# A change to a kernel

A Trainium2 kernel in raw Bass. Each change is traced through the code before it is run; then its result is given, and at the end why.

## The inputs

From the reference program:

~~~python
kernel_name = 'mk_gnn_ffn_d1_gnn_r32_f92a8b'
_drawn_inputs = setup_inputs
def setup_inputs(seed: int=0):
    np.random.seed(seed)
    _w = jnp.asarray
    def _rec_inputs():
        import jax
        import jax.numpy as jnp
        _gk = jax.random.key(seed)
        x = -0.0003019 + 1 * jax.random.normal(jax.random.fold_in(_gk, 1), (10000, 1024), jnp.float32)
        src = jax.random.randint(jax.random.fold_in(_gk, 2), (5000,), 0, 10000, jnp.int32)
        dst = jnp.minimum((10000 * jax.random.uniform(jax.random.fold_in(_gk, 3), (5000,)) ** 2.0).astype(jnp.int32), 9999)
        _o = jnp.argsort(dst, stable=True)
        src = src[_o]
        dst = dst[_o]
        return (x, src, dst)
    x, src, dst = _rec_inputs()
    def _L0_gnn_setup():
        import jax, jax.numpy as jnp
        import numpy as np
        N = 625
        E = 10000
        D_IN = 1024
        D_OUT = 1024
        key = jax.random.key(seed)
        k1, k2, k3, k4 = jax.random.split(key, 4)
        x = jax.random.normal(k1, (N, D_IN), dtype=jnp.float32)
        edge_index = jax.random.randint(k2, (2, E), 0, N, dtype=jnp.int64)
        W = jax.random.normal(k3, (D_OUT, D_IN), dtype=jnp.float32) * (1.0 / np.sqrt(D_IN))
        b = jax.random.normal(k4, (D_OUT,), dtype=jnp.float32) * 0.01
        return {'x': x, 'edge_index': edge_index, 'W': W, 'b': b}
    _L0_gnn_all = _L0_gnn_setup()
    _L0_gnn_in = {k: v for k, v in _L0_gnn_all.items() if k in ('W', 'b')}
    del _L0_gnn_all
    def _L0_ffn_setup():
        import jax, jax.numpy as jnp
        import numpy as np
        B, S, D = (8, 128, 1024)
        E, R, K = (6, 16, 2)
        key = jax.random.key(seed)
        ks = jax.random.split(key, 9)
        sc = 0.02
        return {'x': jax.random.normal(ks[0], (B, S, D), jnp.float32), 'base_W': jax.random.normal(ks[1], (D, D), jnp.float32) * sc, 'base_b': jax.random.normal(ks[2], (D,), jnp.float32) * sc, 'shared_A': jax.random.normal(ks[3], (R, D), jnp.float32) * sc, 'shared_B': jax.random.normal(ks[4], (D, R), jnp.float32) * sc, 'routed_A': jax.random.normal(ks[5], (E, R, D), jnp.float32) * sc, 'routed_B': jax.random.normal(ks[6], (E, D, R), jnp.float32) * sc, 'router_W': jax.random.normal(ks[7], (E, D), jnp.float32) * sc, 'router_b': jax.random.normal(ks[8], (E,), jnp.float32) * sc}
    _L0_ffn_all = _L0_ffn_setup()
    _L0_ffn_in = {k: v for k, v in _L0_ffn_all.items() if k in ('base_W', 'base_b', 'shared_A', 'shared_B', 'routed_A', 'routed_B', 'router_W', 'router_b')}
    del _L0_ffn_all
    return {'x': x, 'src': src, 'dst': dst, 'L0_gnn_W': _L0_gnn_in['W'], 'L0_gnn_b': _L0_gnn_in['b'], 'L0_ffn_base_W': _L0_ffn_in['base_W'], 'L0_ffn_base_b': _L0_ffn_in['base_b'], 'L0_ffn_shared_A': _L0_ffn_in['shared_A'], 'L0_ffn_shared_B': _L0_ffn_in['shared_B'], 'L0_ffn_routed_A': _L0_ffn_in['routed_A'], 'L0_ffn_routed_B': _L0_ffn_in['routed_B'], 'L0_ffn_router_W': _L0_ffn_in['router_W'], 'L0_ffn_router_b': _L0_ffn_in['router_b']}
def setup_inputs(seed=0):
    import zlib
    import numpy as np
    out = dict(_drawn_inputs(seed))
    spreads = {}
    factors = {'L0_gnn_b': 7.577,
     'L0_ffn_base_b': 4.218,
     'L0_ffn_router_W': 7.87,
     'L0_ffn_router_b': 200.0}
    for name, (base, spread) in spreads.items():
        noise = np.random.default_rng([zlib.crc32(name.encode()), seed]).standard_normal(out[name].shape)
        drawn = base * np.exp(spread * noise) if base else spread * noise
        out[name] = jnp.asarray(drawn.astype(out[name].dtype))
    for name, factor in factors.items():
        out[name] = (out[name] * factor).astype(out[name].dtype)
    return out
~~~

## The kernel

This version passes the check below. Parts that the changes do not touch are left out, as marked.

~~~python
from contextlib import ExitStack
import concourse.bass as bass
from concourse import mybir
F32 = mybir.dt.float32
F32R = mybir.dt.float32r
BF16 = mybir.dt.bfloat16
I32 = mybir.dt.int32
U32 = mybir.dt.uint32
ALU = mybir.AluOpType
ACT = mybir.ActivationFunctionType
AX = mybir.AxisListType
P = 128
N = 10000
D = 1024
E = 5000
TILES = -(-N // P)
NPAD = TILES * P
CHUNKS = -(-E // P)
EPAD = CHUNKS * P
KB = D // P
HALF = 512
EXPERTS, RANK, TOPK = 6, 16, 2
ROUTED = RANK
LOGITS = RANK * (EXPERTS + 1)
HCOLS = LOGITS + EXPERTS
KLOW = LOGITS + 1
LN_EPS = 1e-5
GATE_EPS = 1e-6
GROUP = HALF // TILES
GROUPS = -(-CHUNKS // GROUP)
SPILLW = D + 1
FAR = 20000
class Chain:
    def __init__(self, sem, per):
        self.sem, self.per, self.tile, self.at = sem, per, 0, 0
    def start(self, tile):
        self.tile, self.at = tile, 0
    def link(self, eng, ins):
        self.at += 1
        ins.then_inc(self.sem, 1)
        eng.wait_ge(self.sem, self.tile * self.per + self.at)
    def end(self):
        assert self.at == self.per, (self.at, self.per)
class Step:
    def __init__(self, k, q):
        self.k, self.q, self.i = k, q, 2 * k + q
    def has(self, a):
        return not isinstance(self.i, int) or 0 <= self.i + a < TILES
    def tile(self, a):
        return self.i + a
    def par(self, a):
        return (self.q + a) % 2
    def half(self, a):
        return self.k + (self.q + a) // 2
def pipeline(eng, body, first, last):
    a, b = 2, TILES - 2
    b -= (b - a) % 2
    for i in range(first, a):
        body(Step(i // 2, i % 2))
    with eng.Fori(a // 2, b // 2) as k:
        body(Step(k, 0))
        body(Step(k, 1))
    for i in range(b, last + 1):
        body(Step(i // 2, i % 2))
def gnn_ffn(nc, x, src, dst, w_t, b, base_t, a_t, b_low, router_b, out, deg_dram, spill_dram):
    with ExitStack() as ctx:
        def sem(name):
            return ctx.enter_context(nc.semaphore(name))
        def bank(name):
            return ctx.enter_context(nc.psum_tensor(name, [P, HALF], F32))
# ... lines 71 to 73 left out
        def place(name, shape, dt, offset=None):
            n = size[dt]
            for s in shape[1:]:
                n *= s
            here = at[0] if offset is None else offset
            if offset is None:
                at[0] += -(-n // 32) * 32
            return nc.alloc_sbuf_tensor_at(name, shape, dt, offset=here), here
        def sb(name, shape, dt, offset=None):
            return place(name, shape, dt, offset)[0]
# ... lines 84 to 91 left out
        a_raw = sb("a_raw", [P, KB, HCOLS], F32, o)
        bl_hi = sb("bl_hi", [KLOW, D], F32R)
        bl_lo, o = place("bl_lo", [KLOW, D], F32R)
        bl_raw = sb("bl_raw", [KLOW, D], F32, o)
        shared_at = at[0]
        u_hi = sb("u_hi", [P, KB, P], F32R)
        u_lo = sb("u_lo", [P, KB, P], F32R)
        z_hi = sb("z_hi", [P, KB, P], F32R)
        z_lo = sb("z_lo", [P, KB, P], F32R)
        z = sb("z", [P, D], F32)
        y = [sb(f"y{q}", [P, D], F32) for q in range(2)]
        g_hi = sb("g_hi", [P, D], F32R)
        g_lo = sb("g_lo", [P, D], F32R)
        u = sb("u", [P, SPILLW], F32)
        xg = sb("xg", [P, D], F32)
        shared_end = at[0]
        xb = [sb(f"xb{q}", [P, D], F32) for q in range(2)]
        b_rows = sb("b_rows", [P, D], F32)
        ident = sb("ident", [P, P], F32)
        iota = sb("iota", [P, P], F32)
        sel = sb("sel", [P, P], F32R)
        rb_rows = sb("rb_rows", [P, EXPERTS], F32)
        before = sb("before", [P, EXPERTS, EXPERTS], F32)
        slot_row = sb("slot_row", [P, TILES], U32)
        slot_node = sb("slot_node", [P, TILES], F32)
        deg_col = sb("deg_col", [P, TILES], F32)
        tick = sb("tick", [P, 1], F32)
        tick_pool = sb("tick_pool", [P, 1], F32)
        row_now = sb("row_now", [P, 1], U32)
        neg_half = sb("neg_half", [P, 4], F32)
        pin = sb("pin", [P, 4], F32)
        pw = sb("pw", [P, 4], F32)
        st = sb("st", [P, 4, 6], F32)
        mv = sb("mv", [P, 2, 2], F32)
        scale = sb("scale", [P, 2], F32)
        shift = sb("shift", [P, 2], F32)
        dis = [sb(f"dis{q}", [P, 1], F32) for q in range(2)]
        ds = sb("ds", [P, 1], F32)
        sty = sb("sty", [P, 2, 6], F32)
        mvy = sb("mvy", [P, 2], F32)
        piny = sb("piny", [P, 1], F32)
        rstdy = sb("rstdy", [P, 1], F32)
        lg = sb("lg", [P, EXPERTS], F32)
        lg_max = sb("lg_max", [P, 1], F32)
        ex = sb("ex", [P, EXPERTS], F32)
        ex_sum = sb("ex_sum", [P, 1], F32)
        gate = sb("gate", [P, EXPERTS], F32)
        above = sb("above", [P, EXPERTS, EXPERTS], F32)
        tied = sb("tied", [P, EXPERTS, EXPERTS], F32)
        place_of = sb("place_of", [P, EXPERTS], F32)
        wt = sb("wt", [P, EXPERTS], F32)
        wt_sum = sb("wt_sum", [P, 1], F32)
        hs = sb("hs", [P, KLOW], F32)
        hs_hi = sb("hs_hi", [KLOW, P], F32R)
        hs_lo = sb("hs_lo", [KLOW, P], F32R)
# ... lines 147 to 181 left out
        ctx.enter_context(nc.sbuf_tensor("slab", [P, slab // 4 + 16], F32))
# ... lines 183 to 201 left out
        edge_chain = sem("edge_chain")
        row_copied, stats_ok, rstd_ok, scales_ok = (sem("row_copied"), sem("stats_ok"),
                                                    sem("rstd_ok"), sem("scales_ok"))
        g_ok, g_hi_ok, g_lo_ok, self_ok, self_full = (sem("g_ok"), sem("g_hi_ok"), sem("g_lo_ok"),
                                                      sem("self_ok"), sem("self_full"))
        sum_done, u_ok, ut_done, u_hi_ok, u_lo_ok = (sem("sum_done"), sem("u_ok"), sem("ut_done"),
                                                     sem("u_hi_ok"), sem("u_lo_ok"))
        prep_chain = sem("prep_chain")
# ... lines 210 to 227 left out
        spill_keys_done, spill_same_ok, spill_sum_done, spill_sum_ok = (
            sem("spill_keys_done"), sem("spill_same_ok"), sem("spill_sum_done"),
            sem("spill_sum_ok"))
        spill_added, spill_chain, spill_back, spill_pick = (
            sem("spill_added"), sem("spill_chain"), sem("spill_back"), sem("spill_pick"))
        def rows(t):
            return bass.ds(t * P, P)
        block = ctx.enter_context(nc.Block())
        @block.sync
        def _(sp):
            sp.dma_start(src_i[:], src.rearrange("(p c) -> p c", c=CHUNKS)).then_inc(edges_in, 16)
            sp.dma_start(dst_i[:], dst.rearrange("(p c) -> p c", c=CHUNKS)).then_inc(edges_in, 16)
            for k in range(KB):
                sp.dma_start(w_raw[:, k, :], w_t[k * P:(k + 1) * P, :]).then_inc(w_in[k], 16)
            for q in range(2):
                sp.dma_start(xb[q][:], x[q * P:(q + 1) * P, :]).then_inc(x_in[q], 16)
            sp.dma_start(b_rows[:], b.partition_broadcast(P)).then_inc(rows_in, 16)
            sp.dma_start(rb_rows[:], router_b.partition_broadcast(P)).then_inc(rows_in, 16)
            for k in range(KB):
                sp.dma_start(base_raw[:, k, :], base_t[k * P:(k + 1) * P, :]) \
                    .then_inc(base_in[k], 16)
            sp.dma_start(a_raw[:], a_t.rearrange("(k p) n -> p k n", p=P)).then_inc(a_in, 16)
            sp.dma_start(bl_raw[:], b_low).then_inc(bl_in, 16)
            sp.wait_ge(deg_ok, 1)
            sp.dma_start(deg_dram.rearrange("(t p) a -> t (p a)", p=P), deg_t[:]) \
                .then_inc(deg_stored, 16)
            def step(s):
                if s.has(-2):
                    sp.wait_ge(out_ok, 2 * (s.tile(-2) + 1))
                    sp.dma_start(out[rows(s.tile(-2)), :], y[s.par(-2)][:]).then_inc(out_stored, 16)
                if s.has(2):
                    sp.wait_ge(y_ok, 2 * (s.tile(0) + 1))
                    sp.dma_start(xb[s.par(2)][:], x[rows(s.tile(2)), :]) \
                        .then_inc(x_in[s.par(2)], 16)
            pipeline(sp, step, 0, TILES + 1)
            sp.wait_ge(deg_stored, 16)
            sp.wait_ge(out_stored, 16 * TILES)
        @block.gpsimd
        def _(pool):
            nc.gpsimd.memset(ident[:], 0.0).then_inc(zeroed, 1)
            nc.gpsimd.memset(low_b[:], 1.0).then_inc(zeroed, 1)
            nc.gpsimd.memset(before[:], 1.0).then_inc(zeroed, 1)
            nc.gpsimd.iota(iota_i[:], pattern=[[1, P]], base=0, channel_multiplier=0) \
                .then_inc(consts, 1)
            pool.wait_ge(zeroed, 3)
            nc.gpsimd.affine_select(out=ident[:], in_=ident[:], compare_op=ALU.not_equal, fill=1.0,
                                    base=0, pattern=[[-1, P]], channel_multiplier=1) \
                .then_inc(consts, 1)
            nc.gpsimd.affine_select(out=low_b[:], in_=low_b[:], compare_op=ALU.is_gt, fill=0.0,
                                    base=0, pattern=[[1, P]], channel_multiplier=-1) \
                .then_inc(consts, 1)
            nc.gpsimd.affine_select(out=before[:], in_=before[:], compare_op=ALU.is_gt, fill=0.0,
                                    base=0, pattern=[[1, EXPERTS], [-1, EXPERTS]],
                                    channel_multiplier=0).then_inc(consts, 1)
            nc.gpsimd.memset(ones_b[:], 1.0).then_inc(consts, 1)
            nc.gpsimd.memset(tick_pool[:], 1.0)
            nc.gpsimd.memset(ones[:], 1.0).then_inc(consts, 1)
            nc.gpsimd.memset(neg_half[:], -0.5).then_inc(consts, 1)
            nc.gpsimd.memset(pin[:], 1.0).then_inc(consts, 1)
            nc.gpsimd.memset(hs[:], 1.0).then_inc(consts, 1)
            for k in range(KB):
                pool.wait_ge(w_in[k], 16)
                pool.wait_ge(w_hi_ok, k + 1)
                nc.gpsimd.tensor_tensor(w_lo[:, k, :], w_raw[:, k, :], w_hi[:, k, :].bitcast(F32),
                                        ALU.subtract).then_inc(w_lo_ok, 1)
            for k in range(KB):
                pool.wait_ge(base_in[k], 16)
                pool.wait_ge(rest_hi_ok, k + 1)
                nc.gpsimd.tensor_tensor(base_lo[:, k, :], base_raw[:, k, :],
                                        base_hi[:, k, :].bitcast(F32), ALU.subtract) \
                    .then_inc(rest_lo_ok, 1)
            pool.wait_ge(a_in, 16)
            pool.wait_ge(bl_in, 16)
            pool.wait_ge(rest_hi_ok, KB + 2)
            nc.gpsimd.tensor_tensor(a_lo[:], a_raw[:], a_hi[:].bitcast(F32), ALU.subtract) \
                .then_inc(rest_lo_ok, 1)
            nc.gpsimd.tensor_tensor(bl_lo[:], bl_raw[:], bl_hi[:].bitcast(F32), ALU.subtract) \
                .then_inc(rest_lo_ok, 1)
            def gather(t):
                nc.gpsimd.tensor_copy(row_now[:], slot_row[:, bass.ds(t, 1)]).then_inc(row_copied, 1)
                nc.gpsimd.tensor_copy(pin[:, 2:3], deg_col[:, bass.ds(t, 1)]) \
                    .then_inc(row_copied, 1)
                pool.wait_ge(row_copied, 2 * (t + 1))
                nc.gpsimd.tensor_tensor(tick_pool[:], tick_pool[:], tick_pool[:], ALU.mult)
                nc.gpsimd.indirect_dma_start(
                    xg[:], None, x, bass.IndirectOffsetOnAxis(ap=row_now[:, 0:1], axis=0),
                    bounds_check=N - 1, oob_is_err=False).then_inc(rows_gathered, 16)
                nc.gpsimd.indirect_dma_start(
                    pin[:, 3:4], None, deg_dram,
                    bass.IndirectOffsetOnAxis(ap=row_now[:, 0:1], axis=0),
                    bounds_check=N - 1, oob_is_err=False).then_inc(degs_gathered, 16)
            pool.wait_ge(tables_ok, 1)
            pool.wait_ge(deg_stored, 16)
            spills = pool.value_load(spill_flag[0:1, 0:1], min_val=0, max_val=1)
            with pool.If(spills > 0):
                nc.gpsimd.iota(lane_i[:], pattern=[[0, 1]], base=0, channel_multiplier=1) \
                    .then_inc(spill_low_ok, 1)
                nc.gpsimd.memset(spill_low, 1.0).then_inc(spill_low_ok, 1)
                pool.wait_ge(spill_low_ok, 2)
                nc.gpsimd.affine_select(out=spill_low, in_=spill_low, compare_op=ALU.is_gt,
                                        fill=0.0, base=0, pattern=[[-1, P]],
                                        channel_multiplier=1).then_inc(spill_low_ok, 1)
                nc.gpsimd.memset(spill_ones, 1.0).then_inc(spill_low_ok, 1)
                pool.wait_ge(spill_keys_ok, 1)
                nc.gpsimd.memset(u[:], 0.0).then_inc(spill_zeroed, 1)
                nc.gpsimd.memset(xg[:], 0.0).then_inc(spill_zeroed, 1)
                pool.wait_ge(spill_zeroed, 2)
                with pool.Fori(0, TILES + 1) as t:
                    pool.dma_start(spill_dram[rows(t), :], u[:]).then_inc(spill_zero_ok, 16)
                pool.wait_ge(spill_zero_ok, 16 * (TILES + 1))
                pool.wait_ge(deg_stored, 16)
                with pool.Fori(0, CHUNKS) as c:
                    nc.gpsimd.tensor_copy(row_now[:], spill_row[:, bass.ds(c, 1)]) \
                        .then_inc(spill_copied, 1)
                    pool.wait_ge(spill_copied, c + 1)
                    nc.gpsimd.tensor_tensor(tick_pool[:], tick_pool[:], tick_pool[:], ALU.mult)
                    nc.gpsimd.indirect_dma_start(
                        xg[:], None, x, bass.IndirectOffsetOnAxis(ap=row_now[:, 0:1], axis=0),
                        bounds_check=N - 1, oob_is_err=False).then_inc(spill_in, 16)
                    nc.gpsimd.indirect_dma_start(
                        pin[:, 3:4], None, deg_dram,
                        bass.IndirectOffsetOnAxis(ap=row_now[:, 0:1], axis=0),
                        bounds_check=N - 1, oob_is_err=False).then_inc(spill_deg_in, 16)
                    pool.wait_ge(spill_deg_in, 16 * (c + 1))
                    pool.wait_ge(spill_var_ok, c + 1)
                    nc.gpsimd.tensor_tensor(pw[:], pin[:], neg_half[:], ALU.pow) \
                        .then_inc(spill_pow_ok, 1)
                    pool.wait_ge(spill_sum_ok, 2 * (c + 1))
                    nc.gpsimd.tensor_tensor(tick_pool[:], tick_pool[:], tick_pool[:], ALU.mult)
                    nc.gpsimd.indirect_dma_start(
                        spill_dram, bass.IndirectOffsetOnAxis(ap=target[:, 0:1], axis=0), u[:],
                        None, bounds_check=NPAD + P - 1, oob_is_err=True, compute_op=ALU.add) \
                        .then_inc(spill_added, 16)
                    pool.wait_ge(spill_added, 16 * (c + 1))
            nc.gpsimd.memset(xg[:], 0.0).then_inc(consts, 1)
            pool.wait_ge(consts, 10)
            gather(0)
            def step(s):
                if s.has(1):
                    n = s.tile(1)
                    pool.wait_ge(degs_gathered, 16 * (n + 1))
                    pool.wait_ge(stats_ok, n + 1)
                    if not (isinstance(n, int) and n == 0):
                        pool.wait_ge(scales_ok, n)
                        pool.wait_ge(sum_done, n)
                    nc.gpsimd.tensor_tensor(pw[:], pin[:], neg_half[:], ALU.pow) \
                        .then_inc(rstd_ok, 1)
                    pool.wait_ge(self_ok, 2 * (n + 1))
                    nc.gpsimd.tensor_tensor(tick_pool[:], tick_pool[:], tick_pool[:], ALU.mult)
                    with pool.If(spills > 0):
                        pool.dma_start(u[:], spill_dram[rows(n), :], accum_op=ALU.add) \
                            .then_inc(spill_back, 16)
                        pool.wait_ge(spill_back, 16 * (n + 1))
                    pool.sem_inc(self_full, 1)
                if s.has(2):
                    f = s.tile(2)
                    pool.wait_ge(g_hi_ok, f)
                    pool.wait_ge(g_lo_ok, 2 * f)
                    pool.wait_ge(rstd_ok, f)
                    gather(f)
                if s.has(0):
                    c = s.tile(0)
                    pool.wait_ge(ystats_ok, c + 1)
                    nc.gpsimd.tensor_tensor(rstdy[:], piny[:], neg_half[:, 0:1], ALU.pow) \
                        .then_inc(rstdy_ok, 1)
            pipeline(pool, step, -1, TILES - 1)
        @block.scalar
        def _(act):
            for k in range(KB):
                act.wait_ge(w_in[k], 16)
                nc.scalar.activation(w_hi[:, k, :], w_raw[:, k, :], ACT.Copy).then_inc(w_hi_ok, 1)
            for k in range(KB):
                act.wait_ge(base_in[k], 16)
                nc.scalar.activation(base_hi[:, k, :], base_raw[:, k, :], ACT.Copy) \
                    .then_inc(rest_hi_ok, 1)
            act.wait_ge(a_in, 16)
            nc.scalar.activation(a_hi[:], a_raw[:], ACT.Copy).then_inc(rest_hi_ok, 1)
            act.wait_ge(bl_in, 16)
            nc.scalar.activation(bl_hi[:], bl_raw[:], ACT.Copy).then_inc(rest_hi_ok, 1)
            def prepare(s):
                n = s.tile(1)
                first = isinstance(n, int) and n == 0
                act.wait_ge(scales_ok, n + 1)
                if not first:
                    act.wait_ge(ut_done, 2 * n)
                nc.scalar.activation(u[:, 0:D], xb[s.par(1)][:], ACT.Identity,
                                     bias=shift[:, 0:1], scale=scale[:, 0:1]).then_inc(self_ok, 1)
                nc.scalar.activation(u[:, D:D + 1], dis[s.par(1)][:], ACT.Copy) \
                    .then_inc(self_ok, 1)
                act.wait_ge(g_ok, n + 1)
                if not first:
                    act.wait_ge(sum_done, n)
                nc.scalar.activation(g_hi[:], xg[:], ACT.Copy).then_inc(g_hi_ok, 1)
            def step(s):
                if s.has(1):
                    prepare(s)
                if s.has(-1):
                    p = s.tile(-1)
                    for h in range(2):
                        act.wait_ge(zt_done, 2 * p + h + 1)
                        if h == 0 and s.has(-2):
                            act.wait_ge(second_done, 2 * p)
                        nc.scalar.activation(z_hi[:, 4 * h:4 * h + 4, :],
                                             bt[h][:].rearrange("p (k n) -> p k n", n=P),
                                             ACT.Copy).then_inc(z_hi_ok, 1)
                    act.wait_ge(logits_ok, p + 1)
                    nc.scalar.activation(ex[:], lg[:], ACT.Exp, accum_out=ex_sum[:]) \
                        .then_inc(exp_ok, 1)
                if s.has(1):
                    n = s.tile(1)
                    for h in range(2):
                        act.wait_ge(ut_done, 2 * n + h + 1)
                        if h == 0 and s.has(0):
                            act.wait_ge(first_done, 2 * n)
                        nc.scalar.activation(u_hi[:, 4 * h:4 * h + 4, :],
                                             bt[h][:].rearrange("p (k n) -> p k n", n=P),
                                             ACT.Copy).then_inc(u_hi_ok, 1)
                if s.has(-1):
                    p = s.tile(-1)
                    act.wait_ge(hst_done, p + 1)
                    nc.scalar.activation(hs_hi[:], bm[0:KLOW, 0:P], ACT.Copy).then_inc(hs_hi_ok, 1)
            pipeline(act, step, -1, TILES)
        @block.tensor
        def _(pe):
            pe.wait_ge(hot_ok, 1)
            pe.wait_ge(consts, 9)
            for c in range(CHUNKS):
                last = nc.tensor.matmul(bo[0][0:TILES, c:c + 1], hot_tile[:, c, :], ones_b[:],
                                        start=True, stop=True)
            last.then_inc(counts_done, 1)
            pe.wait_ge(hot_ok, 2)
            for c in range(CHUNKS):
                nc.tensor.matmul(bh[0:TILES, 0:P], hot_tile[:, c, :], hot_local[:, c, :],
# ... lines 461 to 485 left out
            pe.wait_ge(tables_ok, 1)
            spills = pe.value_load(spill_flag[0:1, 0:1], min_val=0, max_val=1)
            with pe.If(spills > 0):
                pe.wait_ge(spill_low_ok, 4)
                with pe.Fori(0, CHUNKS) as c:
                    pe.wait_ge(spill_diag_ok, c + 1)
                    nc.tensor.matmul(bm[:, 0:P], spill_ones, spill_diag, start=True, stop=True) \
# ... lines 493 to 500 left out
            def product(ps, hi, lo, m_hi, m_lo, n, ends):
                for k in range(KB):
                    nc.tensor.matmul(ps, hi[:, k, :], m_hi[:, k, n], start=(k == 0), stop=False)
                    nc.tensor.matmul(ps, hi[:, k, :], m_lo[:, k, n], start=False, stop=False)
                    last = nc.tensor.matmul(ps, lo[:, k, :], m_hi[:, k, n], start=False,
                                            stop=(ends and k == KB - 1))
                return last
            def transposes(of, done):
                for h in range(2):
                    for k in range(4):
                        last = nc.tensor.transpose(bt[h][:, k * P:(k + 1) * P],
                                                   of[:, (4 * h + k) * P:(4 * h + k + 1) * P],
                                                   ident[:])
                    last.then_inc(done, 1)
            def step(s):
                if s.has(0):
                    c = s.tile(0)
                    pe.wait_ge(u_hi_ok, 2 * (c + 1))
                    pe.wait_ge(u_lo_ok, 2 * (c + 1))
                    if not s.has(-1):
                        pe.wait_ge(w_hi_ok, KB)
                        pe.wait_ge(w_lo_ok, KB)
# ... lines 523 to 526 left out
                if s.has(-1):
                    p = s.tile(-1)
# ... lines 529 to 533 left out
                if s.has(-1):
                    p = s.tile(-1)
                    pe.wait_ge(z_hi_ok, 2 * (p + 1))
                    pe.wait_ge(z_lo_ok, 2 * (p + 1))
                    if not s.has(-2):
                        pe.wait_ge(rest_hi_ok, KB + 2)
                        pe.wait_ge(rest_lo_ok, KB + 2)
# ... lines 541 to 544 left out
                if s.has(1):
                    n = s.tile(1)
                    pe.wait_ge(g_hi_ok, n + 1)
                    pe.wait_ge(g_lo_ok, 2 * (n + 1))
                    if s.has(-2):
                        pe.wait_ge(hs_lo_ok, s.tile(-1))
                    for h in range(2):
                        half = slice(h * HALF, (h + 1) * HALF)
                        nc.tensor.matmul(bt[h][:], sel[:], g_hi[:, half], start=True, stop=False)
                        nc.tensor.matmul(bt[h][:], sel[:], g_lo[:, half], start=False, stop=True)
                    nc.tensor.matmul(bm[:, HALF - 2:HALF - 1], sel[:].bitcast(F32), pw[:, 3:4],
                                     start=True, stop=True).then_inc(sum_done, 1)
                if s.has(-1):
                    if s.has(-2):
                        pe.wait_ge(out_ok, 2 * s.tile(-1))
                    product(bo[0][:], z_hi, z_lo, base_hi, base_lo, slice(0, HALF), False)
                if s.has(1):
                    pe.wait_ge(u_ok, s.tile(1) + 1)
                    transposes(u, ut_done)
                if s.has(-1):
                    p = s.tile(-1)
# ... lines 566 to 578 left out
        def _(dve):
            edge = Chain(edge_chain, 10 ** 6)
            edge.start(0)
            def link(ins):
                edge.link(dve, ins)
# ... lines 584 to 594 left out
            def hot(o, of, width):
                return nc.vector.tensor_tensor(
                    o, of.unsqueeze(2).to_broadcast([P, CHUNKS, width]),
                    iota[:, 0:width].unsqueeze(1).to_broadcast([P, CHUNKS, width]), ALU.is_equal)
# ... lines 599 to 649 left out
            dve.wait_ge(tables_ok, 1)
            spills = dve.value_load(spill_flag[0:1, 0:1], min_val=0, max_val=1)
            with dve.If(spills > 0):
                spill = Chain(spill_chain, 6)
                link(nc.vector.scalar_tensor_tensor(parts[:, 1, :], parts[:, 0, :], float(P),
# ... lines 655 to 667 left out
                nc.vector.tensor_scalar(spill_row[:], parts[:, 3, :], float(FAR), None, ALU.add) \
                    .then_inc(spill_keys_ok, 1)
                with dve.Fori(0, CHUNKS) as c:
                    spill.start(c)
                    spill.link(dve, nc.vector.tensor_copy(key_now[:], spill_key[:, bass.ds(c, 1)]))
# ... lines 673 to 675 left out
                    for h in range(2):
                        ins = nc.vector.bn_stats(st[:, h, :], xg[:, h * HALF:(h + 1) * HALF])
                    spill.link(dve, ins)
                    nc.vector.memset(tick[:], 0.0)
# ... lines 680 to 684 left out
                    spill.link(dve, nc.vector.tensor_tensor(scale[:, 1:2], pw[:, 1:2], pw[:, 3:4],
                                                            ALU.mult))
                    nc.vector.tensor_scalar(u[:, 0:D], xg[:], mv[:, 1, 0:1], scale[:, 1:2],
                                            ALU.subtract, ALU.mult)
                    nc.vector.tensor_copy(u[:, D:D + 1], pw[:, 3:4]).then_inc(spill_v_ok, 1)
# ... lines 690 to 692 left out
                    dve.wait_ge(spill_same_ok, c + 1)
                    spill.link(dve, nc.vector.tensor_tensor(spill_diag, same, spill_low, ALU.mult))
                    spill.link(dve, nc.vector.tensor_reduce(earlier[:], spill_diag, AX.X, ALU.add))
                    spill.end()
                    pick = Chain(spill_pick, 5)
                    pick.start(c)
                    pick.link(dve, nc.vector.tensor_scalar(earlier[:], earlier[:], 0.5, None,
                                                           ALU.is_lt))
                    pick.link(dve, nc.vector.scalar_tensor_tensor(
                        earlier[:], key_now[:], 0.0, earlier[:], ALU.is_ge, ALU.mult))
                    pick.link(dve, nc.vector.tensor_scalar(key_now[:], key_now[:], lane[:],
                                                           float(NPAD), ALU.subtract,
                                                           ALU.subtract))
                    pick.link(dve, nc.vector.tensor_tensor(key_now[:], key_now[:], earlier[:],
                                                           ALU.mult))
                    nc.vector.tensor_scalar(target[:], key_now[:], lane[:], float(NPAD), ALU.add,
                                            ALU.add).then_inc(spill_sum_ok, 1)
                    dve.wait_ge(spill_sum_done, c + 1)
                    for h in range(2):
                        nc.vector.tensor_copy(u[:, h * HALF:(h + 1) * HALF], bt[h][:])
                    pick.link(dve, nc.vector.tensor_copy(u[:, D:D + 1], bh[:, 0:1]))
                    pick.end()
                    nc.vector.memset(tick[:], 0.0).then_inc(spill_sum_ok, 1)
            prep = Chain(prep_chain, 6)
            sums_c = Chain(sum_chain, 1)
            yc = Chain(y_chain, 3)
            route = Chain(route_chain, 12)
            def prepare(s):
                n = s.tile(1)
                prep.start(n)
                xt = xb[s.par(1)]
                dve.wait_ge(x_in[s.par(1)], 16 * (s.half(1) + 1))
                for h in range(2):
                    prep.link(dve, nc.vector.bn_stats(st[:, h, :], xt[:, h * HALF:(h + 1) * HALF]))
                dve.wait_ge(rows_gathered, 16 * (n + 1))
                for h in range(2):
                    prep.link(dve, nc.vector.bn_stats(st[:, 2 + h, :],
                                                      xg[:, h * HALF:(h + 1) * HALF]))
                nc.vector.memset(tick[:], 0.0)
                nc.vector.bn_aggr(mv[:, 0, :], st[:, 0:2, :].rearrange("p a b -> p (a b)"))
                prep.link(dve, nc.vector.bn_aggr(mv[:, 1, :],
                                                 st[:, 2:4, :].rearrange("p a b -> p (a b)")))
                nc.vector.tensor_scalar(pin[:, 0:2], mv[:, :, 1], LN_EPS, None, ALU.add) \
                    .then_inc(stats_ok, 1)
                dve.wait_ge(rstd_ok, n + 1)
                if s.has(0):
                    dve.wait_ge(self_ok, 2 * n)
                prep.link(dve, nc.vector.tensor_tensor(scale[:], pw[:, 0:2], pw[:, 2:4], ALU.mult))
                nc.vector.tensor_copy(dis[s.par(1)][:], pw[:, 2:3])
                nc.vector.scalar_tensor_tensor(shift[:], mv[:, :, 0], -1.0, scale[:], ALU.mult,
                                               ALU.mult).then_inc(scales_ok, 1)
                prep.end()
                dve.wait_ge(scales_ok, n + 1)
                nc.vector.tensor_scalar(xg[:], xg[:], scale[:, 1:2], shift[:, 1:2], ALU.mult,
                                        ALU.add).then_inc(g_ok, 1)
                if s.has(0):
                    dve.wait_ge(sum_done, n)
                nc.vector.tensor_scalar(sel[:], iota[:], slot_node[:, bass.ds(n, 1)], None,
                                        ALU.is_equal).then_inc(g_lo_ok, 1)
                dve.wait_ge(g_hi_ok, n + 1)
                nc.vector.tensor_tensor(g_lo[:], xg[:], g_hi[:].bitcast(F32), ALU.subtract) \
                    .then_inc(g_lo_ok, 1)
            def low_parts(s, a, hi, lo, hi_ok, lo_ok):
                for h in range(2):
                    dve.wait_ge(hi_ok, 2 * s.tile(a) + h + 1)
                    nc.vector.tensor_tensor(lo[:, 4 * h:4 * h + 4, :],
                                            bt[h][:].rearrange("p (k n) -> p k n", n=P),
                                            hi[:, 4 * h:4 * h + 4, :].bitcast(F32),
                                            ALU.subtract).then_inc(lo_ok, 1)
            def finish(s):
                t = s.tile(-2)
                for h in range(2):
                    half = slice(h * HALF, (h + 1) * HALF)
                    dve.wait_ge(second_done, 2 * t + h + 1)
                    yh = y[s.par(-2)][:, half]
                    nc.vector.tensor_tensor(yh, bo[h][:], yh, ALU.add).then_inc(out_ok, 1)
            def make_y(s):
                c = s.tile(0)
                yc.start(c)
                if s.has(-2):
                    dve.wait_ge(out_stored, 16 * (c - 1))
                for h in range(2):
                    half = slice(h * HALF, (h + 1) * HALF)
                    dve.wait_ge(first_done, 2 * c + h + 1)
                    nc.vector.scalar_tensor_tensor(y[s.par(0)][:, half], bg[h][:], dis[s.par(0)][:],
                                                   xb[s.par(0)][:, half], ALU.mult, ALU.add) \
                        .then_inc(y_ok, 1)
                    dve.wait_ge(y_ok, 2 * c + h + 1)
                    yc.link(dve, nc.vector.bn_stats(sty[:, h, :], y[s.par(0)][:, half]))
                nc.vector.memset(tick[:], 0.0)
                yc.link(dve, nc.vector.bn_aggr(mvy[:], sty[:].rearrange("p a b -> p (a b)")))
                nc.vector.tensor_scalar(piny[:], mvy[:, 1:2], LN_EPS, None, ALU.add) \
                    .then_inc(ystats_ok, 1)
                yc.end()
            def make_z(s):
                c = s.tile(0)
                dve.wait_ge(rstdy_ok, c + 1)
                nc.vector.tensor_scalar(z[:], y[s.par(0)][:], mvy[:, 0:1], rstdy[:], ALU.subtract,
                                        ALU.mult).then_inc(z_ok, 1)
            def choose(s):
                p = s.tile(-1)
# ... lines 794 to 819 left out
                    .then_inc(route_last, 1)
                nc.vector.tensor_copy(hs[:, 0:ROUTED], bh[:, 0:ROUTED])
                dve.wait_ge(route_last, p + 1)
                nc.vector.tensor_tensor(
                    hs[:, ROUTED:LOGITS].rearrange("p (e r) -> p e r", r=RANK),
                    bh[:, ROUTED:LOGITS].rearrange("p (e r) -> p e r", r=RANK),
                    wt[:].unsqueeze(2).to_broadcast([P, EXPERTS, RANK]), ALU.mult) \
                    .then_inc(hs_ok, 1)
            def add_sum(s):
                n = s.tile(1)
                sums_c.start(n)
                dve.wait_ge(self_full, n + 1)
                dve.wait_ge(sum_done, n + 1)
                sums_c.link(dve, nc.vector.tensor_scalar(
                    ds[:], bm[:, HALF - 2:HALF - 1], u[:, D:D + 1], dis[s.par(1)][:], ALU.add,
                    ALU.mult))
                for h in range(2):
                    half = slice(h * HALF, (h + 1) * HALF)
                    ins = nc.vector.tensor_tensor(u[:, half], bt[h][:], u[:, half], ALU.add)
                ins.then_inc(u_ok, 1)
                nc.vector.scalar_tensor_tensor(xb[s.par(1)][:], b_rows[:], ds[:], xb[s.par(1)][:],
                                               ALU.mult, ALU.add).then_inc(xb_ok, 1)
                sums_c.end()
            def step(s):
                if s.has(-2):
                    finish(s)
                if s.has(1):
                    prepare(s)
                if s.has(-1):
                    low_parts(s, -1, z_hi, z_lo, z_hi_ok, z_lo_ok)
                if s.has(0):
                    dve.wait_ge(xb_ok, s.tile(0) + 1)
                    make_y(s)
                if s.has(-1):
                    choose(s)
                if s.has(1):
                    if not s.has(0):
                        dve.wait_ge(rows_in, 32)
                    add_sum(s)
                if s.has(0):
                    make_z(s)
                if s.has(1):
                    low_parts(s, 1, u_hi, u_lo, u_hi_ok, u_lo_ok)
                if s.has(-1):
                    p = s.tile(-1)
                    dve.wait_ge(hs_hi_ok, p + 1)
                    nc.vector.tensor_tensor(hs_lo[:], bm[0:KLOW, 0:P], hs_hi[:].bitcast(F32),
                                            ALU.subtract).then_inc(hs_lo_ok, 1)
            pipeline(dve, step, -1, TILES + 1)
def kernel(x, src, dst, L0_gnn_W, L0_gnn_b, L0_ffn_base_W, L0_ffn_base_b, L0_ffn_shared_A,
           L0_ffn_shared_B, L0_ffn_routed_A, L0_ffn_routed_B, L0_ffn_router_W, L0_ffn_router_b):
    import numpy as np
    import concourse.bacc as bacc
    from concourse.bass_utils import run_bass_kernel_spmd
    def padded(a, n, fill):
        p = np.full((n,) + a.shape[1:], fill, a.dtype)
        p[:a.shape[0]] = a
        return p
# ... lines 878 to 894 left out
    aps = [nc.dram_tensor(n, v.shape, mybir.dt.from_np(v.dtype), kind="ExternalInput").ap()
           for n, v in arrays.items()]
    out = nc.dram_tensor("out", (NPAD, D), F32, kind="ExternalOutput").ap()
    deg = nc.dram_tensor("deg", (NPAD, 1), F32).ap()
    spill = nc.dram_tensor("spill", (NPAD + P, SPILLW), F32).ap()
# ... lines 900 to 903 left out
~~~

## The check

Each version is built for the chip and then run in the instruction-level simulator with its race detector on. The run must end, and the outputs must be finite and agree with the reference within bounds. A version can fail by a data race, a semaphore race, a deadlock, NaN or inf, wrong values, a read of memory that it has not written, or a refusal by the build. The simulator fills memory that was never written with NaN and refuses most reads of bytes that still belong to an earlier tile. The race detector takes semaphore waits and drains, with what follows from them, as order. Queue order serves between TensorE's matmuls and transposes, except in the row-tile case below; on another engine it does not order a compute instruction's write after an earlier compute instruction's read, whatever the distance. It also counts as data races, when nothing orders them, two engines on one PSUM bank and 32-partition quadrant, reads included; two matmuls from different row tiles of one tiling mode into one bank and quadrant; and two Pool instructions in which different Q7 cores both read or both write the same 16 partitions, the cores being counted from each operand's start partition. A wait on an engine's compute instruction covers its earlier compute instructions. Most reads of SBUF or PSUM bytes last written under another tensor's name are refused, padding included.

## Change 1, to the kernel above

~~~diff
--- before.py
+++ after.py
@@ -372,6 +372,14 @@
                         pool.wait_ge(sum_done, n)
                     nc.gpsimd.tensor_tensor(pw[:], pin[:], neg_half[:], ALU.pow) \
                         .then_inc(rstd_ok, 1)
+                if s.has(2):
+                    f = s.tile(2)
+                    pool.wait_ge(g_hi_ok, f)
+                    pool.wait_ge(g_lo_ok, 2 * f)
+                    pool.wait_ge(rstd_ok, f)
+                    gather(f)
+                if s.has(1):
+                    n = s.tile(1)
                     pool.wait_ge(self_ok, 2 * (n + 1))
                     nc.gpsimd.tensor_tensor(tick_pool[:], tick_pool[:], tick_pool[:], ALU.mult)
                     with pool.If(spills > 0):
@@ -379,12 +387,6 @@
                             .then_inc(spill_back, 16)
                         pool.wait_ge(spill_back, 16 * (n + 1))
                     pool.sem_inc(self_full, 1)
-                if s.has(2):
-                    f = s.tile(2)
-                    pool.wait_ge(g_hi_ok, f)
-                    pool.wait_ge(g_lo_ok, 2 * f)
-                    pool.wait_ge(rstd_ok, f)
-                    gather(f)
                 if s.has(0):
                     c = s.tile(0)
                     pool.wait_ge(ystats_ok, c + 1)
@@ -407,6 +409,10 @@
             def prepare(s):
                 n = s.tile(1)
                 first = isinstance(n, int) and n == 0
+                act.wait_ge(g_ok, n + 1)
+                if not first:
+                    act.wait_ge(sum_done, n)
+                nc.scalar.activation(g_hi[:], xg[:], ACT.Copy).then_inc(g_hi_ok, 1)
                 act.wait_ge(scales_ok, n + 1)
                 if not first:
                     act.wait_ge(ut_done, 2 * n)
@@ -414,13 +420,7 @@
                                      bias=shift[:, 0:1], scale=scale[:, 0:1]).then_inc(self_ok, 1)
                 nc.scalar.activation(u[:, D:D + 1], dis[s.par(1)][:], ACT.Copy) \
                     .then_inc(self_ok, 1)
-                act.wait_ge(g_ok, n + 1)
-                if not first:
-                    act.wait_ge(sum_done, n)
-                nc.scalar.activation(g_hi[:], xg[:], ACT.Copy).then_inc(g_hi_ok, 1)
             def step(s):
-                if s.has(1):
-                    prepare(s)
                 if s.has(-1):
                     p = s.tile(-1)
                     for h in range(2):
@@ -430,6 +430,9 @@
                         nc.scalar.activation(z_hi[:, 4 * h:4 * h + 4, :],
                                              bt[h][:].rearrange("p (k n) -> p k n", n=P),
                                              ACT.Copy).then_inc(z_hi_ok, 1)
+                if s.has(1):
+                    prepare(s)
+                if s.has(-1):
                     act.wait_ge(logits_ok, p + 1)
                     nc.scalar.activation(ex[:], lg[:], ACT.Exp, accum_out=ex_sum[:]) \
                         .then_inc(exp_ok, 1)
@@ -717,7 +720,7 @@
             sums_c = Chain(sum_chain, 1)
             yc = Chain(y_chain, 3)
             route = Chain(route_chain, 12)
-            def prepare(s):
+            def prepare_scales(s):
                 n = s.tile(1)
                 prep.start(n)
                 xt = xb[s.par(1)]
@@ -745,6 +748,8 @@
                 dve.wait_ge(scales_ok, n + 1)
                 nc.vector.tensor_scalar(xg[:], xg[:], scale[:, 1:2], shift[:, 1:2], ALU.mult,
                                         ALU.add).then_inc(g_ok, 1)
+            def prepare_low(s):
+                n = s.tile(1)
                 if s.has(0):
                     dve.wait_ge(sum_done, n)
                 nc.vector.tensor_scalar(sel[:], iota[:], slot_node[:, bass.ds(n, 1)], None,
@@ -844,9 +849,11 @@
                 if s.has(-2):
                     finish(s)
                 if s.has(1):
-                    prepare(s)
+                    prepare_scales(s)
                 if s.has(-1):
                     low_parts(s, -1, z_hi, z_lo, z_hi_ok, z_lo_ok)
+                if s.has(1):
+                    prepare_low(s)
                 if s.has(0):
                     dve.wait_ge(xb_ok, s.tile(0) + 1)
                     make_y(s)
~~~

### Trace

1. Hunks, in order.
   - Pool `step`: `gather(f)` (writes `row_now`, `pin[:, 2:4]`, `xg`, `tick_pool`) moves ahead of the `self_ok` wait, the `tick_pool` multiply, the spill DMA into `u` and `sem_inc(self_full, 1)`.
   - ACT `prepare`: the `g_hi` copy moves ahead of the two writes of `u`.
   - ACT `step`: `z_hi` copies come before `prepare`; `Exp` stays after it.
   - DVE: `prepare` is split. `prepare_scales` ends at `g_ok`; `prepare_low` (`sel`, `g_lo`) runs after `low_parts` for z.
   - No shape, bank or semaphore total changes.

2. Deadlock, first trip (i = -1, n = 0)? Pool waits degs 16 and `stats_ok` 1, then does the pow, giving `rstd_ok` 1. DVE gives `scales_ok` 1 and `g_ok` 1. ACT takes `g_ok` 1 and gives `g_hi_ok` 1. DVE reaches `g_lo_ok` 2. Pool gathers tile 1. ACT gives `self_ok` 2, and Pool gives `self_full` 1. No wait points backwards.

3. Deadlock, middle trip (i = 5, n = 6, p = 4)? ACT first needs `zt_done` 9 and 10. `z_ok` for tile 4 came from `make_z` one step earlier. The PE lines with the z transposes are left out, so their exact waits are unseen. DVE needs `rstd_ok` 7, which Pool gives after `sum_done` 6, from the previous step. Then `low_parts` takes `z_hi_ok`, and `prepare_low` takes `g_hi_ok` 7, which ACT gives after `z_hi` with no further DVE help than `g_ok` 7. `self_ok` 14 needs `ut_done` 12, from the previous step. PE takes `z_lo_ok` before its `g_lo_ok` 14 wait, which matches the new DVE order. On the last trips `has(2)` and then `has(1)` fall away together with their partners. No cycle appears in the printed lines.

4. Does the earlier gather overwrite `xg` or `pin` too soon? Readers of `xg` are the stats, the scale pass, ACT's `g_hi` and DVE's `g_lo`. `pool.wait_ge(g_hi_ok, f)` and `pool.wait_ge(g_lo_ok, 2 * f)` cover them. The pow reads `pin`; `pool.wait_ge(rstd_ok, f)` orders it before the new copy. `row_now` was read by the previous DMAs, and `degs_gathered` plus `stats_ok` (behind `rows_gathered`) close that.

5. `u`, `g_hi` and PSUM. ACT writes `u` after `ut_done` 2n; `g_hi` is written after `sum_done` n; `sel` likewise. `scale` and `shift` are still protected by `dve.wait_ge(self_ok, 2 * n)`. PE rewrites `bt` with the sums only after `z_hi_ok` and `z_lo_ok` at 2(p+1), so z readers are finished. These close.

6. The neighbours of the moved Pool instructions remain. `gather` contains `nc.gpsimd.tensor_tensor(tick_pool[:], tick_pool[:], tick_pool[:], ALU.mult)`, and so does the self part. Each both reads and writes `tick_pool`. Are consecutive ones ordered?
   - Before, self tick to gather tick: `pool.wait_ge(row_copied, 2 * (t + 1))` waits on a later Pool copy, which covers the self tick.
   - Before, gather tick of tile n to self tick of tile n: the Pool pow lay between, raising `rstd_ok` n+1; DVE waited on it and gave `scales_ok` n+1; ACT waited on that and gave `self_ok` 2(n+1), which Pool awaited. The chain covers the gather tick.

7. After the change, at i = -1: pow gives `rstd_ok` 1; `gather(1)` does its copies, waits for `row_copied` 4, runs its tick and issues two DMAs; then comes `wait_ge(self_ok, 2)` and the self tick. `self_ok` 2 comes from `rstd_ok` 1, `scales_ok` 1 and `g_ok` 1, all produced before and independently of `gather(1)`'s tick. ACT may have raised it before that tick even starts. The gather DMAs' completions, `rows_gathered` and `degs_gathered` at 32, are awaited only in the next step. So no wait reaches from the gather tick to the self tick.

8. Does Pool queue order supply it? Under the check it does not order a write after an earlier read on this engine. The Trainium skill's GPSIMD page also says that completion does not hold back the next Pool instruction, though its stale-byte case concerns different cores. The first tick reads `tick_pool` and the second writes it, with only DMA issues and an already-met wait between. No drain is printed. The spill `If` comes after the second tick and adds nothing. The same pair recurs for n = 1, 2 and on, up to the last trip with `has(2)`.

9. Could the passing code already contain such a pair? The initial memset is covered by `consts` 10; the spill loop's ticks are separated by `spill_sum_ok` (behind `spill_pow_ok`) and by `spill_copied`. Every printed pair was ordered, so this one is new.

10. Weighing: liveness, `xg`, `pin`, `u` and PSUM hold in what is printed. The unordered rewrite of `tick_pool`, reached in the first step on every schedule, is the fault expected first. Values would stay 1.0, so only the race detector would show it. The remaining doubt is whether a Pool DMA issue counts as order. The forecast is a data race.

Verdict before the run: it fails with a data race (chance of passing: 20 in 100).

### Result

The version failed with a data race.

~~~text
RaceCondition: Single-core race (core 0)
READ(tick_pool_84) without proper synchronization with prior op WRITE(tick_pool_84) which is Pool instruction #46, but this READ is only synchronized with Pool instructions through #45.
Prior Instruction I-416 :  PL TensorTensor wait:S[row_copied]>=4 out=[dt.float32@tick_pool_84_set:[[1, 128], [1, 1]]] in=[dt.float32@tick_pool_84_set:[[1, 128], [1, 1]], dt.float32@tick_pool_84_set:[[1, 128], [1, 1]]] op=AluOpType.mult 
Current Instruction I-424 :  PL TensorTensor wait:S[self_ok]>=2 out=[dt.float32@tick_pool_84_set:[[1, 128], [1, 1]]] in=[dt.float32@tick_pool_84_set:[[1, 128], [1, 1]], dt.float32@tick_pool_84_set:[[1, 128], [1, 1]]] op=AluOpType.mult 
~~~

## Trying a fix

Step 7 of the trace found it. I-416, with row_copied>=4, is the tick inside gather(1), Pool #46; I-424, with self_ok>=2, is the self tick. Pool is synchronized only through #45, so reading tick_pool can overtake #46's write.

~~~diff
--- before.py
+++ after.py
@@ -208,4 +208,5 @@
                                                      sem("u_hi_ok"), sem("u_lo_ok"))
         prep_chain = sem("prep_chain")
+        gather_ticked = sem("gather_ticked")
         sum_chain = sem("sum_chain")
         first_done, y_ok, ystats_ok, rstdy_ok, z_ok = (sem("first_done"), sem("y_ok"),
@@ -309,5 +310,6 @@
                     .then_inc(row_copied, 1)
                 pool.wait_ge(row_copied, 2 * (t + 1))
-                nc.gpsimd.tensor_tensor(tick_pool[:], tick_pool[:], tick_pool[:], ALU.mult)
+                nc.gpsimd.tensor_tensor(tick_pool[:], tick_pool[:], tick_pool[:], ALU.mult) \
+                    .then_inc(gather_ticked, 1)
                 nc.gpsimd.indirect_dma_start(
                     xg[:], None, x, bass.IndirectOffsetOnAxis(ap=row_now[:, 0:1], axis=0),
@@ -317,4 +319,5 @@
                     bass.IndirectOffsetOnAxis(ap=row_now[:, 0:1], axis=0),
                     bounds_check=N - 1, oob_is_err=False).then_inc(degs_gathered, 16)
+                pool.wait_ge(gather_ticked, t + 1)
             pool.wait_ge(tables_ok, 1)
             pool.wait_ge(deg_stored, 16)
~~~

Each gather raises gather_ticked once and waits for t + 1, so its tick finishes before the self tick, on every trip. The next gather's row_copied wait covers the self tick; on the last trip the pow and self_ok do. The wait needs only an already issued Pool instruction, so no cycle arises. The risks are one more semaphore and a later fault in the reordered DVE, ACT or left-out PE lines that this early stop hid. Success is likely. Chance of passing: 86 in 100.

The patched version passed the check.

The run confirms that ordering the gather multiply before the self multiply removes the race, and that no second fault was hiding behind it; the patched version was not run on a chip. The patch orders the reported pair and keeps the whole reordering. It adds a wait for the multiply at the end of each `gather`. In effect it only quiets the check: in the printed lines `tick_pool` holds 1.0 with or without it. For `gather(0)` alone the old chain already gave that order. No other printed place needs mending.

## Why change 1 failed

The message supplies the rule: a read needs synchronization with the prior write, even on Pool. Before the change, the gather multiply preceded the pow, so `scales_ok` carried its completion onward to the self multiply.

Only the checker objects for this pair: the memset puts 1.0 there, every product is 1.0, and no printed line uses it otherwise, so a stale read gives the same value. A chip was not run.

The trace in hindsight. The forecast was right, and step 7 decided it. Step 8 argued from "a write after an earlier read", a true rule; the message names another conflict of the same pair, a read after a write.

Step 9 is false for the spill branch: "the initial memset is covered by `consts` 10". That wait follows the spill loop; on that path `pool.wait_ge(spill_low_ok, 2)` already covers the memset.

The result settles step 10's doubt: the two gather DMA issues between the multiplies gave no order. Step 3 rested partly on left-out PE lines; the patched version keeps the reordered schedule and ends, so its deadlock question is settled in the simulator.

To carry over. When a Pool block is moved past a signalled instruction, recheck which wait covers each of its unsignalled instructions, dummy multiplies on shared scratch included. A semaphore chain that starts before the block's new place no longer covers it.
